# A change to a kernel

A Trainium2 kernel in raw Bass. Each change is traced through the code before it is run; then its result is given, and at the end why.

## The inputs

From the reference program:

~~~python
kernel_name = 'mk_flamingo_gated_d4_seqx_r4_d1a5c8'
~~~

The reference program's inputs, by name, type and shape:

~~~text
x: float32 [2, 1024, 256]
ctx_1024: float32 [2, 64, 256]
fside_BxS2_0: float32 [2, 64]
mask_BxSxS2_ik1: int32 [2, 1024, 64]
g_xattn: float32 [4]
g_ffn: float32 [4]
L0_xattn_Wq: float32 [256, 256]
L0_xattn_Wk: float32 [256, 256]
L0_xattn_Wv: float32 [256, 256]
L0_xattn_Wo: float32 [256, 256]
L0_ffn_Wg: float32 [8, 256]
L0_ffn_W1: float32 [8, 256, 1024]
L0_ffn_b1: float32 [8, 1024]
L0_ffn_W2: float32 [8, 1024, 256]
L0_ffn_b2: float32 [8, 256]
L1_xattn_Wq: float32 [256, 256]
L1_xattn_Wk: float32 [256, 256]
L1_xattn_Wv: float32 [256, 256]
L1_xattn_Wo: float32 [256, 256]
L1_ffn_ln1_w: float32 [256]
L1_ffn_ln2_w: float32 [256]
L1_ffn_Wq: float32 [256, 256]
L1_ffn_bq: float32 [256]
L1_ffn_Wk: float32 [256, 64]
L1_ffn_bk: float32 [64]
L1_ffn_Wv: float32 [256, 64]
L1_ffn_bv: float32 [64]
L1_ffn_qn_w: float32 [16]
L1_ffn_kn_w: float32 [16]
L1_ffn_Wg: float32 [16, 16]
L1_ffn_bg: float32 [16]
L1_ffn_Wo: float32 [256, 256]
L1_ffn_bo: float32 [256]
L1_ffn_Wr: float32 [256, 8]
L1_ffn_br: float32 [8]
L1_ffn_W1: float32 [8, 256, 1024]
L1_ffn_b1: float32 [8, 1024]
L1_ffn_W2: float32 [8, 512, 256]
L1_ffn_b2: float32 [8, 256]
L2_xattn_Wq: float32 [256, 256]
L2_xattn_bq: float32 [256]
L2_xattn_Wk: float32 [256, 256]
L2_xattn_bk: float32 [256]
L2_xattn_Wv: float32 [256, 256]
L2_xattn_bv: float32 [256]
L2_ffn_weight_q: int8 [256, 256]
L2_ffn_weight_scale: float32 [256]
L2_ffn_bias: float32 [256]
L3_xattn_ln_media_w: float32 [256]
L3_xattn_ln_media_b: float32 [256]
L3_xattn_ln_lat_w: float32 [256]
L3_xattn_ln_lat_b: float32 [256]
L3_xattn_Wq: float32 [256, 512]
L3_xattn_Wk: float32 [256, 512]
L3_xattn_Wv: float32 [256, 512]
L3_xattn_Wout: float32 [512, 256]
L3_ffn_gate_w: float32 [16, 256]
L3_ffn_w1: float32 [16, 128, 256]
L3_ffn_w2: float32 [16, 256, 128]
L3_ffn_sfc1: float32 [512, 256]
L3_ffn_sfc2: float32 [512, 256]
L3_ffn_sfc3: float32 [256, 512]
~~~

## The kernel

This version passes the check below. Parts that the changes do not touch are left out, as marked.

~~~python
from contextlib import ExitStack
import numpy as np
import concourse.bass as bass
from concourse import mybir
ALU = mybir.AluOpType
ACT = mybir.ActivationFunctionType
AX = mybir.AxisListType
F32 = mybir.dt.float32
F32R = mybir.dt.float32r
BF16 = mybir.dt.bfloat16
I32 = mybir.dt.int32
U32 = mybir.dt.uint32
I8 = mybir.dt.int8
NT = 16
CAP = 538
NB1, NB3 = 23, 47
RXA = 34 * 128
# ... lines 18 to 20 left out
SML = {}
# ... lines 22 to 37 left out
        self.sem, self.n = sem, 0
def settle(e, own, ins):
    own.n += 1
    ins.then_inc(own.sem, 1)
    e.wait_ge(own.sem, own.n)
# ... lines 43 to 55 left out
def build(nc, d, out):
    with ExitStack() as ctx:
# ... lines 58 to 60 left out
        psum = ctx.enter_context(nc.psum_tensor("psum", [128, 8, 512], F32))
        def sem(name):
            return ctx.enter_context(nc.semaphore(name))
        def sems(name, n):
            return [sem(f"{name}{i}") for i in range(n)]
# ... lines 66 to 68 left out
        xb0, yb0 = dram("xb0", RXA), dram("yb0", 8 * CAP)
        xb1, yb1 = dram("xb1", NB1 * 128), dram("yb1", NB1 * 128)
        xb3, yb3 = dram("xb3", NB3 * 128), dram("yb3", NB3 * 128)
        def view(off, *dims, mem=arena):
            n = int(np.prod(dims))
            v = mem[:, off:off + n]
            if len(dims) == 1:
                return v
            names = "abcdef"[:len(dims)]
            return v.rearrange(f"p ({' '.join(names)}) -> p {' '.join(names)}",
                               **{k: s for k, s in zip(names, dims)})
# ... lines 80 to 82 left out
        XN = view(4096, NT, 256)
        oXT, oAW, oW, oR, oC = 8192, 12288, 16384, 32768, 49152
        XT = view(oXT, 2, 2048)
        oS = oC + NCST
        cst = lambda n: view(oC + CST[n][0], CST[n][1])
        sml = lambda n: view(oS + SML[n][0], SML[n][1])
# ... lines 89 to 105 left out
        xn = lambda t: XN[:, t, :]
# ... lines 107 to 112 left out
        s_x, s_bn, s_rs, s_xn = sem("x_tile"), sem("bn_stats"), sem("rstd"), sem("xn_tile")
        s_tp, s_xt = sem("turned"), sem("xt_cols")
        def mm(e, o, l, r, start, stop):
            return e.matmul(o, l, r, start=start, stop=stop, skip_group_check=True)
# ... lines 117 to 119 left out
        def pool_rstd(e, n, t, eps=1e-5, scale=1.0):
            e.wait_ge(s_bn, n)
            settle(e, pool, e.tensor_scalar(VE[:, t:t + 1], MV[:, t, 1:2], scale, eps, ALU.mult, ALU.add))
            e.tensor_tensor(RS[:, t:t + 1], VE[:, t:t + 1], cst("nhalf")[:, 0:1], ALU.pow).then_inc(s_rs, 1)
        def dve_norm(e, n, t, src=xs):
            e.wait_ge(s_rs, n)
            e.tensor_scalar(xn(t), src(t), MV[:, t, 0:1], RS[:, t:t + 1], ALU.subtract, ALU.mult).then_inc(s_xn, 1)
# ... lines 127 to 133 left out
        def pe_turn(e, r, i, need, src=xn):
            pt = psum[:, 6 + i % 2, :].rearrange("p (t k q) -> p t k q", t=2, k=2)
            e.wait_ge(*need)
            if i >= 2:
                e.wait_ge(s_xt, 8 * r + r // 7 + i - 1)
            for t in range(2):
                for k in range(2):
                    m = e.transpose(pt[:, t, k, :], src(2 * i + t)[:, 128 * k:128 * k + 128], ident)
            m.then_inc(s_tp, 1)
        def act_turn(e, r, i, cols=None):
            pt = psum[:, 6 + i % 2, :].rearrange("p (t k q) -> p t k q", t=2, k=2)
            ov = XT[:, :, 256 * i:256 * i + 256].rearrange("p k (t q) -> p t k q", t=2)
            e.wait_ge(s_tp, 8 * r + r // 7 + i + 1)
            if cols is None:
                e.activation(ov, pt, ACT.Copy).then_inc(s_xt, 1)
            else:
                for k in range(2):
                    m = e.activation(ov[:, :, k, :], pt[:, :, k, :], ACT.Identity, bias=cols[1][:, k:k + 1],
                                     scale=cols[0][:, k:k + 1])
                m.then_inc(s_xt, 1)
# ... lines 154 to 199 left out
        VP = view(oR + 6144, 2, 8, 34)
# ... lines 201 to 205 left out
        ON = view(oXT, 2, 256)
# ... lines 207 to 221 left out
        s_pv, s_on, s_to, s_ot, s_wo = sem("values"), sem("o_normed"), sem("o_turned"), sem("o_kept"), sem("o_prod")
# ... lines 223 to 277 left out
        def dve_heads(e, L):
# ... lines 279 to 294 left out
            for h in range(2):
                for b in range(2):
                    ov = (VP if L else VP0)[64 * h:64 * h + 64, b, :, 16 * h:16 * h + 16]
# ... lines 298 to 304 left out
        def dve_normalise(e, L, t, bank):
# ... lines 306 to 309 left out
            ov = ON[:, t % 2, :].rearrange("p (q h c) -> p q h c", q=8, h=2)
# ... lines 311 to 430 left out
        def pe_xattn(e, L):
            pe_heads(e, L)
            B = 16 * L
            for i in range(NT + 5):
# ... lines 435 to 458 left out
                if 0 <= t < NT:
                    e.wait_ge(s_ea, 16 * (L - 1) + t + 1)
                    e.wait_ge(s_ed, 16 * (L - 1) + t + 1)
                    if t:
                        e.wait_ge(s_on, PVB[L] + t)
# ... lines 464 to 466 left out
        def act_xattn(e, L):
            act_heads(e, L)
            for i in range(NT + 4):
                t = i - 2
                if 0 <= t < NT:
# ... lines 472 to 474 left out
                    e.activation(EV[:, t % 2, 0:4, :], psum[:, 4, :].rearrange("p (q n) -> p q n", q=4),
                                 ACT.Copy).then_inc(s_ea, 1)
# ... lines 477 to 485 left out
        def dve_xattn(e, L):
# ... lines 487 to 490 left out
            for i in range(NT + 5):
# ... lines 492 to 516 left out
                if 0 <= t < NT:
                    dve_normalise(e, L, t, 6)
                    if L == 2:
                        e.wait_ge(s_on, PVB[L] + t + 1)
                        e.scalar_tensor_tensor(out=xs(t), in0=ON[:, t % 2, :], scalar=TG[:, L:L + 1], in1=xs(t),
                                               op0=ALU.mult, op1=ALU.add).then_inc(s_x, 1)
                        dve_next_norm(e, 2 * L + 1, t)
        def pool_xattn(e, L):
            pool_heads(e, L)
            lag = 5 if L == 1 else 3
            for i in range(1, NT + lag):
# ... lines 528 to 532 left out
                t = i - lag
                if 0 <= t < NT:
                    pool_rstd(e, 16 * (2 * L + 1) + t + 1, t)
        s_lg, s_gx, s_ge = sem("logits"), sem("gate_args"), sem("gate_exps")
        s_scan, s_rk, s_tot = sem("scanned"), sem("ranks"), sem("totals")
        s_slot, s_er, s_sct = sem("slots"), sem("block_experts"), sems("scattered", 3)
        s_gth = sems("gathered", 8)
        def pe_logits(e, r, t, PL, w, E):
            e.wait_ge(s_xt, 8 * r + r // 7 + t // 2 + 1)
            for k in range(2):
                m = mm(e, PL[:, t, :], XT[:, k, 128 * t:128 * t + 128], w[:, E * k:E * k + E], k == 0, k == 1)
            if t == NT - 1:
                m.then_inc(s_lg, 1)
        def pe_turn_logits(e, r, need, src, w, E):
            PL = psum[:, 0, 0:NT * E].rearrange("p (t e) -> p t e", t=NT)
            for i in range(9):
                if i < 8:
                    pe_turn(e, r, i, need(i), src)
                if i:
                    pe_logits(e, r, 2 * i - 2, PL, w, E)
                    pe_logits(e, r, 2 * i - 1, PL, w, E)
# ... lines 554 to 601 left out
        def dve_pick(e, OH, add, E, KT, o, dst):
# ... lines 603 to 606 left out
                settle(e, dve, e.tensor_tensor(TMP, TMP, OH, ALU.mult))
            else:
# ... lines 609 to 615 stand in the diff
        def pool_gather(e, buf, idx, col, dst, s):
            e.indirect_dma_start(dst, None, buf, bass.IndirectOffsetOnAxis(idx[:, col:col + 1], 0)).then_inc(s_gth[s], 16)
# ... lines 618 to 623 left out
        f0_IS, f0_IG = view(o + 16328, 32).bitcast(U32), f0_IDF[:, 0, :].bitcast(U32)
        W1P, W2P = rview(oW + 8192, 2, 2, 1024), rview(oW + 12288, 2, 8, 256)
        XP, HP = rview(oXT, 2, 2, CAP + 2), rview(o + 4160, 2, 8, CAP + 2)
        f0_B2, f0_Y = view(oXT + 2160, 2, 256), view(oXT + 2672, 3, 256)
        f0_Xg, f0_HF = view(o + 1600, 2, 5, 256), view(o + 12800, 2, CAP + 2)
# ... lines 629 to 634 left out
        s_f0b = sems("b2_in", 2)
        def raw_w1(x, k):
            return view(oW + 4096 * (x % 2), 2, 1024)[:, k]
        def raw_w2(x, h):
            return view(oW + 4096 * (x % 2) + 2048, 2, 1024)[:, h]
        def parts_w2(h):
            return tuple(w[:, 4 * h:4 * h + 4].rearrange("p f n -> p (f n)") for w in (W2P[:, 0], W2P[:, 1]))
        def act_hi(e, dst, src, sig):
            e.activation(dst, src, ACT.Copy).then_inc(sig, 1)
# ... lines 644 to 736 left out
        def act_ffn0(e):
# ... lines 738 to 749 left out
            for x in range(8):
                for f in range(8):
# ... lines 752 to 755 left out
                    e.activation(hf.rearrange("p (c n) -> p c n", c=2), psum[:, bk:bk + 2, 0:270], ACT.Gelu,
                                 bias=sml("b1c")[:, 8 * x + f:8 * x + f + 1]).then_inc(s_gelu, 1)
                    if f % 2 == 0:
# ... lines 759 to 761 left out
                        e.activation(HP[:, 0, f, :], hf, ACT.Copy).then_inc(s_ha, 1)
# ... lines 763 to 767 left out
        def dve_ffn0(e):
            PL = psum[:, 0, 0:128].rearrange("p (t e) -> p t e", t=NT)
# ... lines 770 to 786 left out
            e.tensor_copy(f0_IG, POS).then_inc(s_slot, 1)
# ... lines 788 to 796 left out
            e.wait_ge(s_slot, 1)
# ... lines 798 to 831 left out
            for t in range(NT):
                for k in range(2):
                    s = (2 * t + k) % 8
                    e.wait_ge(s_gth[s], 16 * (t // 4 + 1))
# ... lines 836 to 839 left out
                m.then_inc(s_x, 1)
                dve_next_norm(e, 2, t)
# ... lines 842 to 848 stand in the diff
            for t in range(NT + 3):
                if t < NT:
                    if t >= 4:
                        e.wait_ge(s_x, 16 + t - 3)
                    for k in range(2):
                        pool_gather(e, yb0, f0_IG, NT * k + t, f0_G[:, (2 * t + k) % 8, :], (2 * t + k) % 8)
                if t >= 3:
                    pool_rstd(e, 32 + t - 2, t - 3)
        def sp_ffn0(e):
            def load_w(x):
                e.wait_ge(s_w1d, 2 * (x - 1))
                e.wait_ge(s_w2d, 2 * (x - 1))
                e.dma_start(view(oW + 4096 * (x % 2), 4096), d["w0"][x]).then_inc(s_w0[x % 2], 16)
            def load_rows(x):
                if x >= 2:
                    e.wait_ge(s_tu, 3 * (x - 1))
                e.dma_start(f0_Xg[:, x % 2, 0:4, :], xb0[CAP * x:CAP * x + 512, :].rearrange(
                    "(a p) n -> p a n", p=128)).then_inc(s_rin[x % 2], 16)
                e.dma_start(f0_Xg[0:26, x % 2, 4, :], xb0[CAP * x + 512:CAP * x + CAP, :]).then_inc(s_rin[x % 2], 16)
# ... lines 868 to 873 left out
            e.wait_ge(s_sct[0], 16 * 32)
# ... lines 875 to 879 left out
            for x in range(8):
# ... lines 881 to 884 left out
                for a in range(5):
                    n = 128 if a < 4 else 26
                    e.wait_ge(s_yd, 5 * x + a + 1)
                    e.dma_start(yb0[CAP * x + 128 * a:CAP * x + 128 * a + n, :], f0_Y[0:n, ny % 3, :]).then_inc(
# ... lines 889 to 893 left out
            e.dma_start(view(oAW, 2048), d["aw"][2]).then_inc(s_aw[0], 16)
# ... lines 895 to 916 left out
        H2 = view(o + 8192, NT, 256)
# ... lines 918 to 921 left out
        f1_Lg, f1_SLOT, f1_SLI = view(f1_w + 256, NT, 8), view(f1_w + 2460, 16), view(f1_w + 2476, 16).bitcast(U32)
# ... lines 923 to 935 left out
        s_bin, s_wm, s_bh = sem("bias_in"), sem("moe_w_in"), sem("bias_parts")
# ... lines 937 to 940 left out
        def sp_ffn1(e):
            e.wait_ge(s_x, 48)
# ... lines 943 to 1204 left out
        def dve_ffn1(e):
# ... lines 1206 to 1306 left out
            for g in range(4):
                for t in range(4 * g, 4 * g + 4):
                    e.wait_ge(s_wo1, t + 1)
                    e.tensor_tensor(xn(t), psum[:, 2 + t % 4, 0:256], xn(t), ALU.add).then_inc(s_xa, 1)
                e.wait_ge(s_rs2, g + 2)
                for t in range(4 * g, 4 * g + 4):
                    e.tensor_scalar(H2[:, t, :], xn(t), RS2[:, t:t + 1], None, ALU.mult).then_inc(s_h2, 1)
# ... lines 1314 to 1319 left out
            PL = psum[:, 0, 0:128].rearrange("p (t e) -> p t e", t=NT)
# ... lines 1321 to 1328 left out
            e.sem_inc(s_slot, 1)
            e.sem_inc(s_er, 1)
            e.wait_ge(s_sct[1], 16 * 16)
# ... lines 1332 to 1344 left out
        def pool_ffn1(e):
            e.wait_ge(s_x, 48)
            settle(e, pool, e.memset(view(o + 10752, 1104), 0.0))
            e.memset(VX[:, :, :, 16:17], 1.0).then_inc(s_vx, 2)
            e.wait_ge(s_xn, 64)
# ... lines 1350 to 1354 left out
            rstd2(slice(0, NT), 1.0)
# ... lines 1356 to 1378 left out
            for g in range(4):
                for t in range(4 * g, 4 * g + 4):
                    e.wait_ge(s_xa, t + 1)
                    e.tensor_tensor(xn(t), xn(t), sml("bob"), ALU.add).then_inc(s_xb, 1)
                e.wait_ge(s_sm, 4 * g + 4)
# ... lines 1384 to 1390 stand in the diff
        m_W8, m_WB = view(q0, 128).bitcast(I32), view(q0 + 128, 2, 128).bitcast(BF16)
        m_AMX, m_XSC, m_INV, NMAG = view(q0 + 512, NT), view(q0 + 528, NT), view(q0 + 544, NT), view(q0 + 560, 1)
# ... lines 1393 to 1396 left out
        m_CN = view(oW + 14848, 256)
# ... lines 1398 to 1405 left out
        def sp_mid(e):
            e.wait_ge(s_bu, 2 * NB1)
# ... lines 1408 to 1410 left out
            e.dma_start(view(oW, 4096), d["w3a"]).then_inc(s_w3, 16)
        def dve_combine1(e, t):
            s = t % 8
            e.wait_ge(s_gth[s], 64 + 16 * (t // 8 + 1))
            settle(e, dve, e.tensor_tensor(m_G[:, s, :], m_G[:, s, :], xn(t), ALU.add))
            e.scalar_tensor_tensor(out=xs(t), in0=m_G[:, s, :], scalar=TG[:, 5:6], in1=xs(t), op0=ALU.mult,
                                   op1=ALU.add).then_inc(s_x, 1)
            e.wait_ge(s_x, 48 + t + 1)
            dve_stats(e, t)
        def dve_mid(e):
            e.wait_ge(s_bu, 2 * NB1)
# ... lines 1422 to 1429 left out
            e.tensor_scalar(m_CN, m_CN, MV[:, 15, 0:1], RS[:, 15:16], ALU.subtract, ALU.mult).then_inc(s_xn, 1)
# ... lines 1431 to 1438 left out
            for i in range(NT + 8):
                t = i - 6
                if 0 <= t < NT:
                    e.wait_ge(s_qbi, t + 1)
                    e.tensor_tensor(xs(t), m_V[:, t % 3, :], xs(t), ALU.add).then_inc(s_x, 1)
                    e.wait_ge(s_x, 64 + after8(t))
# ... lines 1445 to 1449 left out
                if 0 <= t < NT:
                    e.wait_ge(s_qm, t + 1)
                    if t >= 3:
                        e.wait_ge(s_x, 64 + after8(t - 3))
# ... lines 1454 to 1456 left out
                if 0 <= t < NT:
                    dve_norm(e, 81 + after2(t), t)
                    e.wait_ge(s_xn, 81 + after2(t))
# ... lines 1460 to 1464 left out
                    e.tensor_scalar(m_Q1[:, t % 3, :], xn(t), m_INV[:, t:t + 1], MAG, ALU.mult, ALU.add).then_inc(s_q1, 1)
                t = i - 3
                if 0 <= t < NT:
# ... lines 1468 to 1471 left out
                    e.tensor_tensor(m_ON[:, t % 2, :].rearrange("p (q h c) -> p q h c", q=8, h=2),
                                    pv[:, :, 0:32].rearrange("p q (h c) -> p q h c", h=2), bc(rc, 3, 16),
                                    ALU.mult).then_inc(s_on, 1)
                    e.wait_ge(s_on, PVB[2] + t + 1)
                    e.scalar_tensor_tensor(out=xs(t), in0=m_ON[:, t % 2, :], scalar=TG[:, 2:3], in1=xs(t), op0=ALU.mult,
                                           op1=ALU.add).then_inc(s_x, 1)
                    e.wait_ge(s_x, 64 + after2(t))
# ... lines 1479 to 1534 left out
        def act_turn6(e, i):
            pt = psum[:, 7, :].rearrange("p (t k q) -> p t k q", t=2, k=2)
            ov = XT[:, :, 256 * i:256 * i + 256].rearrange("p k (t q) -> p t k q", t=2)
# ... lines 1538 to 1541 left out
            m.then_inc(s_xt, 1)
        def pe_mid(e):
# ... lines 1544 to 1546 left out
            e.wait_ge(s_xt, 48)
            for i in range(NT + 9):
# ... lines 1549 to 1573 left out
                if 0 <= t < NT:
                    e.wait_ge(s_ea, 16 + t + 1)
                    if t:
                        e.wait_ge(s_on, PVB[2] + t)
# ... lines 1578 to 1591 left out
                if i == 17:
                    e.wait_ge(s_w3, 16)
                    e.wait_ge(s_xt, 52)
# ... lines 1595 to 1597 left out
        def act_mid(e):
            act_heads(e, 2)
            e.wait_ge(s_mk, 2)
            for i in range(NT + 9):
                t = i
                if t < NT:
# ... lines 1604 to 1606 left out
                    e.activation(SXA[:, t % 2, :], psum[:, 0:2, :].rearrange("p a n -> p (a n)"), ACT.Copy).then_inc(s_scp, 1)
# ... lines 1608 to 1614 left out
                if 0 <= t < NT:
# ... lines 1616 to 1618 left out
                    e.activation(EV[:, t % 2].rearrange("p q n -> p (q n)"), psum[:, 2:4, :].rearrange("p a n -> p (a n)"),
                                 ACT.Copy).then_inc(s_ea, 1)
                t = i - 4
                if 0 <= t < NT:
# ... lines 1623 to 1629 left out
                    e.activation(m_QTT[:, t % 3].rearrange("p k n -> p (k n)"), psum[:, 5, 0:128].bitcast(BF16),
                                 ACT.Copy).then_inc(s_qk, 1)
# ... lines 1632 to 1635 left out
        x3_WQ, x3_WK, x3_WV = view(oW, 2, 512), view(oW + 1024, 2, 512), view(oW + 2048, 2, 512)
        x3_WO, x3_CN, x3_CT = view(oW + 3072, 4, 256), m_CN, view(oCTX, 2, 128)
        x3_K1, x3_K2 = rview(o, 2, 2, 1088), rview(oW + 4096, 2, 2, 1088)
# ... lines 1639 to 1649 stand in the diff
        def side3(G, j):
            n = G // 2
            if j == 1 and G:
                return ("s", G - 1, 0)
            if j == 2 and G + 2 < 16:
# ... lines 1655 to 1662 stand in the diff
        SIDE3 = FIRST3 + [side3(G, j) for G in range(16) for j in range(9) if side3(G, j)] + [("s", 15, 0), ("o", 15, 0),
# ... lines 1664 to 1670 stand in the diff
        def block3(G):
            return G // 8, G // 2 % 4, G % 2
        def tiles3(G, i):
            t = 8 * (G // 8) + 4 * (G % 2) + 2 * i
            return t, t + 1
        def high3(a):
            return slice(64 * a, 64 * a + 64)
        def keys3(c):
            return slice(512 * c, 512 * c + 512 if c < 2 else 1088)
        def pe_side3(e, s):
            kind, a, c = s
            bk, was = SIDE3_BANK[s], SIDE3_WAS[s]
            if was is not None:
                if was[0] == "o":
                    e.wait_ge(s_x, 96 + tiles3(was[1], was[2])[1] + 1)
                else:
                    if was[0] in "kqm":
# ... lines 1688 to 1693 stand in the diff
            if kind == "k":
                n = 512 if c < 2 else 64
                for k in range(2):
                    m = mm(e, psum[:, bk, 0:n], x3_WK[:, k, 128 * p:128 * p + 128], src[:, k, :], k == 0, k == 1)
            elif kind == "v":
                for x in range(4 if c < 2 else 1):
                    for k in range(2):
                        m = mm(e, psum[0:rows, bk, 128 * x:128 * x + 128], src[:, k, rows * x:rows * x + rows],
                               x3_WV[:, k, 128 * p:128 * p + 128], k == 0, k == 1)
            elif kind == "q":
                b, p, h = block3(a)
                for k in range(2):
                    m = mm(e, psum[:, bk, :], x3_WQ[:, k, 128 * p:128 * p + 128],
                           XT[:, k, 1024 * b + 512 * h:1024 * b + 512 * h + 512], k == 0, k == 1)
            elif kind == "m":
                e.wait_ge(s_mx, 48 + a + 1)
                for t in range(4):
                    m = mm(e, psum[0:65, bk, 128 * t:128 * t + 128], x3_NM[:, t, :], ident, True, True)
            elif kind == "s":
                e.wait_ge(s_pa, 8 * a + 8)
                for x in range(2):
                    m = mm(e, psum[64 * x:64 * x + 64, bk, :], ones[:, 0:64], x3_AC[:, a % 2, x, :], True, True)
            else:
# ... lines 1717 to 1723 stand in the diff
            kind, a, c = s
            if kind == "o":
                return
            bk = SIDE3_BANK[s]
            e.wait_ge(s_mi, SIDE3_AT[s] + 1)
            if kind == "k":
                for x in range(2):
                    e.activation(x3_K1[high3(x), a % 2, x, keys3(c)], psum[high3(x), bk, 0:512 if c < 2 else 64],
                                 ACT.Copy).then_inc(s_mo, 1)
                for x in range(2):
                    e.wait_ge(s_mo, SIDE3_KEPT[s] - 3 + x)
                    e.activation(x3_K1[high3(1 - x), a % 2, x, keys3(c)], x3_K1[high3(x), a % 2, x, keys3(c)],
                                 ACT.Copy).then_inc(s_mo, 1)
            elif kind == "v":
                if c < 2:
                    m = e.activation(x3_VF[:, a % 2, 4 * c:4 * c + 4, :].rearrange("p x n -> p (x n)"), psum[:, bk, :],
                                     ACT.Copy)
                else:
                    m = e.activation(x3_VF[0:64, a % 2, 8, :], psum[0:64, bk, 0:128], ACT.Copy)
                m.then_inc(s_mo, 1)
            elif kind == "q":
                for x in range(2):
                    e.activation(x3_Q1[high3(x), a % 3, x, :], psum[high3(x), bk, :], ACT.Copy).then_inc(s_mo, 1)
                for x in range(2):
                    e.wait_ge(s_mo, SIDE3_KEPT[s] - 3 + x)
                    e.activation(x3_Q2[high3(x), a % 3, x, :], x3_Q1[high3(x), a % 3, x, :], ACT.Copy).then_inc(s_mo, 1)
            elif kind == "m":
# ... lines 1751 to 1757 stand in the diff
            bk = SIDE3_BANK[s]
            if kind in "kq":
                for x in range(2):
                    r = high3(x)
                    e.wait_ge(s_mo, SIDE3_KEPT[s] - 3 + x)
# ... lines 1763 to 1771 left out
            elif kind == "o":
                e.wait_ge(s_mi, SIDE3_AT[s] + 1)
                for y, t in enumerate(tiles3(a, c)):
                    e.scalar_tensor_tensor(out=xs(t), in0=psum[:, bk, 256 * y:256 * y + 256], scalar=TG[:, 3:4], in1=xs(t),
                                           op0=ALU.mult, op1=ALU.add).then_inc(s_x, 1)
                for t in tiles3(a, c):
                    e.wait_ge(s_x, 96 + t + 1)
# ... lines 1779 to 1788 left out
        def pe_rough3(e, G, i):
            n, (bk, at) = G // 2, rough3(G, i)
            if at % 17 == 0:
                e.wait_ge(s_lo3, SIDE3_LOW["q", G, 0])
                e.wait_ge(s_mo, SIDE3_KEPT["k", n, 1 if G == 0 else 2])
# ... lines 1794 to 1799 left out
            if i == 0:
                if G == 0:
                    e.wait_ge(s_mo, SIDE3_KEPT["k", 0, 2])
# ... lines 1803 to 1826 left out
        def pe_scores3(e, G, j):
# ... lines 1828 to 1833 left out
            if j == 0:
                e.wait_ge(s_mo, SIDE3_KEPT["m", G, 0])
                e.wait_ge(s_lo3, SIDE3_LOW["m", G, 0])
            for a in range(2):
                r = slice(0, 65 if a == 0 else 128)
                m = mm(e, psum[0:rows, 2 * (g % 2) + a, :], x3_K2[r, n % 2, a, kt], x3_Q2[r, G % 3, a, :], False, True)
            m.then_inc(s_sc, 1)
        def pe_values3(e, G, j):
            n, g, rows = G // 2, 9 * G + j, 128 if j < 8 else 64
            e.wait_ge(s_ex, 48 + g + 1)
            if j == 0 and G:
                e.wait_ge(s_oc, G)
# ... lines 1846 to 1856 left out
            e.activation(x3_P[0:rows, g % 4].rearrange("p a n -> p (a n)"),
                         psum[0:rows, bk:bk + 2, :].rearrange("p a n -> p (a n)"), ACT.Exp, scale=0.125).then_inc(s_ex, 1)
# ... lines 1859 to 1876 stand in the diff
            e.wait_ge(s_ex, 48 + g + 1)
            if j == 1:
# ... lines 1879 to 1885 left out
        def sp_xattn3(e):
            e.wait_ge(s_xt, 57)
# ... lines 1888 to 1894 stand in the diff
            for k in range(2):
                m = e.transpose(psum[:, 5, 128 * k:128 * k + 128], x3_CN[:, 128 * k:128 * k + 128], ident)
            m.then_inc(s_tp, 1)
            e.wait_ge(s_xt, 57)
            pe_side3(e, FIRST3[6])
            pe_side3(e, FIRST3[7])
            for r in rough_order3(0):
                pe_rough3(e, 0, r)
            pe_side3(e, FIRST3[8])
            e.wait_ge(s_mo, SIDE3_KEPT[FIRST3[7]])
            e.wait_ge(s_lo3, SIDE3_LOW[FIRST3[7]])
            e.wait_ge(s_one, 1)
            for G in range(16):
                for j in range(9):
# ... lines 1909 to 1915 left out
                    if side3(G, j):
                        pe_side3(e, side3(G, j))
# ... lines 1918 to 1927 stand in the diff
                m = e.activation(x3_CT[:, k, :], psum[:, 5, 128 * k:128 * k + 128], ACT.Identity,
                                 bias=sml("mbc")[:, k:k + 1], scale=sml("mwc")[:, k:k + 1])
            m.then_inc(s_xt, 1)
            for s in FIRST3[6:]:
                act_side3(e, s)
            for G in range(16):
                for j in range(9):
                    act_weigh3(e, G, j)
                    if j == 1 and G:
# ... lines 1937 to 1944 stand in the diff
            for i, r in enumerate(rough_order3(0)):
                dve_rough3(e, 0, r)
# ... lines 1947 to 1950 left out
            for G in range(16):
                for j in range(9):
# ... lines 1953 to 1956 left out
                    if side3(G, j):
                        dve_side3(e, side3(G, j))
# ... lines 1959 to 1968 stand in the diff
            e.wait_ge(s_x, 96)
            e.wait_ge(s_xt, 57)
            for n in range(2):
                settle(e, pool, e.tensor_scalar(x3_K2[0:64, n, 1, :], bc(ones[0:64, 0], 1, 1088), 0.0, None, ALU.mult))
                settle(e, pool, e.tensor_copy(x3_K2[64:65, n, 0, :], bc(ones[64:65, 0], 1, 1088)))
                settle(e, pool, e.tensor_copy(x3_K2[0:1, n, 1, :], bc(ones[0:1, 0], 1, 1088)))
# ... lines 1975 to 1987 stand in the diff
        f3_HS = view(o, 4, 2048)
        f3_w = o + 8192
        f3_Lg, f3_W12 = view(f3_w + 3200, NT, 16), view(f3_w + 3456, 2, NT)
        f3_GW = view(oT + 378, 16)
        f3_SLOT, f3_SLI = view(f3_w + 3488, 32), view(f3_w + 3520, 32).bitcast(U32)
        f3_S1 = view(f3_w + 3600, 2, 512)
        f3_q = f3_w + 4624
        f3_XG, f3_XGT, f3_H = view(f3_q, 4, 256), view(f3_q + 1024, 3, 2, 128), view(f3_q + 1792, 2, 128)
        f3_HTT, f3_Y, f3_SGM = view(f3_q + 2048, 2, 128), view(f3_q + 2304, 3, 256), view(f3_q + 3072, 2, 128)
        f3_G = view(oW + 4096, 32, 256)
        s_sg, s_hs = sem("shared_gate"), sem("shared_h")
        RIN3, ROUT3 = (320, 304, 0, 0), (416, 384, 208)
        def sp_ffn3(e):
            def load(j):
                if j >= 4:
                    e.wait_ge(s_bt, 23 + j - 3)
                e.dma_start(f3_XG[:, j % 4, :], xb3[128 * j:128 * j + 128, :]).then_inc(s_rin[j % 4], 16)
            e.wait_ge(s_sct[2], 16 * 32)
            for j in range(4):
                load(j)
            for j in range(NB3 + 2):
                if j + 4 < NB3:
# ... lines 2010 to 2014 left out
        def pe_shared(e, c):
            for f in range(4):
                n = 4 * c + f
                b1 = 2 * (n % 2) + 2
                e.wait_ge(s_xt, 57 + 2 * c + 2)
# ... lines 2020 to 2053 left out
            for t in range(4 * c, 4 * c + 4):
                dve_shared_down(e, t)
        def dve_experts(e, t):
            e.wait_ge(s_yd, 40 + t + 1)
            for k in range(2):
                e.wait_ge(s_gth[(2 * t + k) % 8], 96 + 16 * (t // 4 + 1))
                m = e.scalar_tensor_tensor(out=xs(t), in0=f3_G[:, 2 * t + k, :], scalar=f3_W12[:, k, t:t + 1], in1=xs(t),
                                           op0=ALU.mult, op1=ALU.add)
                if k == 0:
# ... lines 2063 to 2069 stand in the diff
            e.wait_ge(s_er, 2)
            for c in range(2):
# ... lines 2072 to 2079 left out
            def up(j):
# ... lines 2081 to 2084 left out
                for k in range(2):
                    m = mm(e, psum[:, 2 + j % 2, 0:128], f3_XGT[:, j % 3, k, :],
                           f3_W1[:, bass.ds(regs[j], 1), k, :].rearrange("p e n -> p (e n)"), k == 0, k == 1)
# ... lines 2088 to 2093 left out
            def down(j):
                e.wait_ge(s_ba, 23 + j + 1)
                e.wait_ge(s_bo, 23 + j - 1) if j >= 2 else e.wait_ge(s_yd, 48)
                mm(e, psum[:, 6 + j % 2, 0:256], f3_HTT[:, j % 2, :],
                   f3_W2[:, bass.ds(regs[j], 1), :].rearrange("p e n -> p (e n)"), True, True).then_inc(s_bd, 1)
            regs = {}
# ... lines 2100 to 2106 stand in the diff
                if j + 2 < NB3:
                    turn(j + 2)
                if 1 <= j <= NB3:
# ... lines 2110 to 2112 left out
            e.wait_ge(s_bh_, 23 + NB3)
            e.wait_ge(s_ba, 23 + NB3)
            e.wait_ge(s_bo, 23 + NB3)
# ... lines 2116 to 2123 stand in the diff
                act_shared(e, c)
            def keep(j):
# ... lines 2126 to 2128 left out
                e.activation(f3_XGT[:, j % 3, :, :].rearrange("p k n -> p (k n)"), psum[:, j % 2, 0:256],
                             ACT.Copy).then_inc(s_bx, 1)
            keep(0)
            keep(1)
            for j in range(NB3 + 2):
                if j < NB3:
# ... lines 2135 to 2138 left out
                if j + 2 < NB3:
                    keep(j + 2)
                if j >= 2:
# ... lines 2142 to 2144 left out
                        e.wait_ge(s_rout[y % 3], ROUT3[y % 3] + 16 * (y // 3))
                    e.activation(f3_Y[:, y % 3, :], psum[:, 6 + y % 2, 0:256], ACT.Copy).then_inc(s_bo, 1)
# ... lines 2147 to 2158 stand in the diff
            e.wait_ge(s_ge, 3)
            settle(e, dve, e.tensor_scalar(f3_W12[:, 0, :], f3_GW, 1.0, None, ALU.add))
            settle(e, dve, e.reciprocal(f3_W12[:, 0, :], f3_W12[:, 0, :]))
            settle(e, dve, e.tensor_scalar(f3_W12[:, 0, :], f3_W12[:, 0, :], TG[:, 7:8], None, ALU.mult))
            e.tensor_tensor(f3_W12[:, 1, :], f3_W12[:, 0, :], f3_GW, ALU.mult)
            V1 = dve_blocks(e, 2, 16, NB3, f3_w)
            e.sem_inc(s_er, 1)
            e.wait_ge(s_rk, 3)
            dve_pick(e, OH, V1, 16, 32, f3_w, f3_SLOT)
            settle(e, dve, e.tensor_copy(f3_SLI, f3_SLOT))
            e.sem_inc(s_slot, 1)
            for c in range(2):
                dve_shared(e, c)
            for j in range(NB3 + 1):
                if j < NB3:
# ... lines 2174 to 2192 left out
            for t in range(12, NT):
                dve_experts(e, t)
# ... lines 2195 to 2209 stand in the diff
            for t in range(NT):
                if STAGES == 8:
                    e.wait_ge(s_fx, t + 1)
                else:
                    e.wait_ge(s_x, 16 * (STAGES - 1) + t + 1)
# ... lines 2215 to 2401 left out
~~~

## The check

Each version is built for the chip and then run in the instruction-level simulator with its race detector on. The run must end, and the outputs must be finite and agree with the reference within bounds. A version can fail by a data race, a semaphore race, a deadlock, NaN or inf, wrong values, a read of memory that it has not written, or a refusal by the build. The simulator fills memory that was never written with NaN and refuses most reads of bytes that still belong to an earlier tile. The race detector takes semaphore waits and drains, with what follows from them, as order. Queue order serves between TensorE's matmuls and transposes, except in the row-tile case below; on another engine it does not order a compute instruction's write after an earlier compute instruction's read, whatever the distance. It also counts as data races, when nothing orders them, two engines on one PSUM bank and 32-partition quadrant, reads included; two matmuls from different row tiles of one tiling mode into one bank and quadrant; and two Pool instructions in which different Q7 cores both read or both write the same 16 partitions, the cores being counted from each operand's start partition. A wait on an engine's compute instruction covers its earlier compute instructions. Most reads of SBUF or PSUM bytes last written under another tensor's name are refused, padding included.

## Change 1, to the kernel above

~~~diff
--- before.py
+++ after.py
@@ -609,7 +609,7 @@
                 settle(e, dve, e.tensor_tensor(TMP, R, OH, ALU.mult))
             settle(e, dve, e.tensor_reduce(dst, TMP.rearrange("p e k -> p k e"), AX.X, ALU.add))
         def pool_scatter(e, n, buf, src, idx, cols, bound):
-            for c in range(cols):
+            for c in cols:
                 e.indirect_dma_start(
                     buf, bass.IndirectOffsetOnAxis(idx[:, c:c + 1], 0), src(c % NT), None,
                     bounds_check=bound, oob_is_err=False).then_inc(s_sct[n], 16)
@@ -842,7 +842,7 @@
         def pool_ffn0(e):
             e.wait_ge(s_slot, 1)
             e.wait_ge(s_zero, N_ZERO)
-            pool_scatter(e, 0, xb0, xn, f0_IS, 32, 8 * CAP - 1)
+            pool_scatter(e, 0, xb0, xn, f0_IS, range(32), 8 * CAP - 1)
             for s in range(3):
                 e.wait_ge(s_rout[s], 16 * len(range(s, 40, 3)))
             e.wait_ge(s_dn, 40)
@@ -1384,7 +1384,7 @@
                 rstd2(slice(4 * g, 4 * g + 4), 1.0 / 256)
             e.wait_ge(s_slot, 2)
             e.wait_ge(s_h2, NT)
-            pool_scatter(e, 1, xb1, lambda t: H2[:, t, :], f1_SLI, 16, NB1 * 128 - 1)
+            pool_scatter(e, 1, xb1, lambda t: H2[:, t, :], f1_SLI, range(16), NB1 * 128 - 1)
         q0 = oW + 8192
         m_G, m_AM = view(oW + 4096, 8, 256), view(oW + 6144, 512).bitcast(BF16).rearrange("p (t l) -> p t l", t=NT)
         m_MI, m_ON = view(oW + 6656, 1024).bitcast(I32), view(oW + 7680, 2, 256)
@@ -1639,11 +1639,13 @@
         x3_Q1, x3_Q2 = rview(o + 4352, 3, 2, 512), rview(oAW, 3, 2, 512)
         x3_VF, x3_P, x3_AC = view(o + 7424, 2, 9, 128), view(o + 9728, 4, 2, 512), view(o + 13824, 2, 2, 512)
         x3_MX, x3_M1, x3_NM = view(o + 15872, 4, 2, 3), view(o + 15896, 4, 2), view(o + 15904, 4, 65)
-        x3_SM, x3_RC, x3_OE = view(oAW + 3072, 512), view(oAW + 3584, 512), view(4096, 4, 1024)
+        x3_SM, x3_RC = view(oAW + 3072, 512), view(oAW + 3584, 512)
+        x3_OE = [view(oW + 8448 + 1024 * p, 1024) for p in range(3)] + [view(oW + 15360, 1024)]
         s_mi, s_mo, s_lo3 = sem("side_made"), sem("side_kept"), sem("low_parts")
         s_one = sem("ones_rows")
         s_am, s_ar = sem("rough_scores"), sem("rough_maxima")
         s_pa, s_oc = sem("keys_summed"), sem("values_kept")
+        s_rc3 = sem("divisors_made")
         FIRST3 = [("k", 0, 0), ("k", 0, 1), ("q", 0, 0), ("v", 0, 0), ("v", 0, 1), ("q", 1, 0), ("k", 0, 2), ("v", 0, 2),
                   ("m", 0, 0)]
         FIRST_BANK3 = (0, 1, 2, 3, 0, 1, 7, 4, 7)
@@ -1655,8 +1657,8 @@
                 return ("q", G + 2, 0)
             if 3 <= j <= 5 and n + 1 < 8:
                 return ("v" if G % 2 else "k", n + 1, j - 3)
-            if 6 <= j <= 7 and G >= 7 and (G - 1) // 2 % 4 == 3:
-                return ("o", G - 1, j - 6)
+            if 6 <= j <= 7 and G in (8, 9, 15):
+                return ("o", G - 1 if G == 15 else G - 2, j - 6)
             if j == 8 and G + 1 < 16:
                 return ("m", G + 1, 0)
             return None
@@ -1664,7 +1666,7 @@
                                                                                                ("o", 15, 1)]
         SIDE3_AT = {s: i for i, s in enumerate(SIDE3)}
         SIDE3_BANK = {s: FIRST_BANK3[i] if i < 9 else 7 for i, s in enumerate(SIDE3)}
-        SIDE3_BANK["o", 15, 1] = 5
+        SIDE3_BANK["o", 15, 0], SIDE3_BANK["o", 15, 1] = 0, 1
         SIDE3_WAS = {s: next((x for x in SIDE3[:i][::-1] if SIDE3_BANK[x] == SIDE3_BANK[s]), None) for i, s in enumerate(SIDE3)}
         SIDE3_KEPT = {s: sum({"k": 4, "q": 4, "o": 0}.get(x[0], 1) for x in SIDE3[:i + 1]) for i, s in enumerate(SIDE3)}
         SIDE3_LOW = {s: sum({"k": 2, "q": 2, "m": 1}.get(x[0], 0) for x in SIDE3[:i + 1]) for i, s in enumerate(SIDE3)}
@@ -1688,6 +1690,8 @@
                         e.wait_ge(s_lo3, SIDE3_LOW[was])
                     if was[0] in "vms":
                         e.wait_ge(s_mo, SIDE3_KEPT[was])
+            if s == ("o", 14, 0):
+                e.wait_ge(s_xt, 61)
             if kind in "kv":
                 b, p, rows = a // 4, a % 4, 128 if c < 2 else 64
                 src = XT[:, :, 1024 * b + 512 * c:1024 * b + 512 * c + 512] if c < 2 else x3_CT[:, :, 64 * b:64 * b + 64]
@@ -1717,7 +1721,7 @@
                 e.wait_ge(s_on, 40 + a + 1 + (c if a == 15 else 0))
                 for y, t in enumerate(tiles3(a, c)):
                     for p in range(4):
-                        m = mm(e, psum[:, bk, 256 * y:256 * y + 256], x3_OE[:, p, 128 * (t % 8):128 * (t % 8) + 128],
+                        m = mm(e, psum[:, bk, 256 * y:256 * y + 256], x3_OE[p][:, 128 * (t % 8):128 * (t % 8) + 128],
                                x3_WO[:, p, :], p == 0, p == 3)
             m.then_inc(s_mi, 1)
         def act_side3(e, s):
@@ -1751,7 +1755,7 @@
                 e.activation(x3_Q2[0:64, a % 3, 1, :], psum[0:64, bk, :], ACT.Copy).then_inc(s_mo, 1)
             else:
                 if a:
-                    e.wait_ge(s_on, 40 + a)
+                    e.wait_ge(s_rc3, 4 * a)
                 e.activation(x3_SM, psum[:, bk, :], ACT.Copy).then_inc(s_mo, 1)
         def dve_side3(e, s):
             kind, a, c = s
@@ -1859,18 +1863,31 @@
         def act_values3(e, G):
             b, p, h = block3(G)
             e.wait_ge(s_pv, 40 + 9 * G + 9)
-            e.activation(x3_OE[:, p, 512 * h:512 * h + 512], psum[:, 4, :], ACT.Copy).then_inc(s_oc, 1)
-        def dve_divide3(e, G, i):
-            b, p, h = block3(G)
+            e.activation(x3_OE[p][:, 512 * h:512 * h + 512], psum[:, 4, :], ACT.Copy).then_inc(s_oc, 1)
+        def quarters3(G, j):
+            if G == 15:
+                return [0, 1] if j == 2 else [2] if j == 3 else [3] if j == 4 else []
+            if G % 2:
+                return [j - 3] if 3 <= j <= 6 else []
+            return [0] if j == 5 else [1, 2] if j == 6 else [3] if j == 7 else []
+        def dve_divisors3(e, G, i):
             if i == 0:
                 e.wait_ge(s_mo, SIDE3_KEPT["s", G, 0])
-            m = e.reciprocal(x3_RC[:, 128 * i:128 * i + 128], x3_SM[:, 128 * i:128 * i + 128])
-            if i == 3 or (G, i) == (15, 1):
-                c = slice(0, 512) if G < 15 else slice(128 * i - 128, 128 * i + 128)
-                settle(e, dve, m)
-                e.wait_ge(s_oc, G + 1)
-                ov = x3_OE[:, p, 512 * h + c.start:512 * h + c.stop]
-                e.tensor_tensor(ov, ov, x3_RC[:, c], ALU.mult).then_inc(s_on, 1)
+                if G:
+                    e.wait_ge(s_on, 40 + G)
+            e.reciprocal(x3_RC[:, 128 * i:128 * i + 128], x3_SM[:, 128 * i:128 * i + 128]).then_inc(s_rc3, 1)
+        def pool_divide3(e, G):
+            b, p, h = block3(G)
+            e.wait_ge(s_rc3, 4 * G + 4)
+            e.wait_ge(s_oc, G + 1)
+            ov = x3_OE[p][:, 512 * h:512 * h + 512]
+            e.tensor_tensor(ov, ov, x3_RC, ALU.mult).then_inc(s_on, 1)
+        def dve_divide3(e, G, c):
+            b, p, h = block3(G)
+            e.wait_ge(s_rc3, 4 * G + c.stop // 128)
+            e.wait_ge(s_oc, G + 1)
+            ov = x3_OE[p][:, 512 * h + c.start:512 * h + c.stop]
+            e.tensor_tensor(ov, ov, x3_RC[:, c], ALU.mult).then_inc(s_on, 1)
         def pool_sum3(e, G, j):
             g, rows = 9 * G + j, 128 if j < 8 else 64
             ac = x3_AC[0:rows, G % 2]
@@ -1888,7 +1905,18 @@
             e.wait_ge(s_x, 96)
             e.dma_start(view(oW + 12288, 3072), d["w3b"][:, 8192:8192 + 3072]).then_inc(s_w3, 16)
             e.wait_ge(s_sc, 48 + 144)
-            e.dma_start(view(oW + 4096, 8192), d["w3b"][:, 0:8192]).then_inc(s_wm, 16)
+            e.dma_start(view(oW + 4096, 4096), d["w3b"][:, 0:4096]).then_inc(s_wm, 16)
+            e.wait_ge(s_x, 112)
+            e.dma_start(view(oW + 8192, 4096), d["w3b"][:, 4096:8192]).then_inc(s_wm, 16)
+        PL3 = psum[:, 5, 0:256].rearrange("p (t e) -> p t e", t=NT)
+        def pe_next3(e, i):
+            if i in (1, 5):
+                e.wait_ge(s_mo, SIDE3_KEPT["s", 14 if i == 1 else 15, 0])
+            if i < 8:
+                pe_turn(e, 7, i, (s_xn, 113 + 2 * i + 2))
+            if i:
+                pe_logits(e, 7, 2 * i - 2, PL3, sml("wg3"), 16)
+                pe_logits(e, 7, 2 * i - 1, PL3, sml("wg3"), 16)
         def pe_xattn3(e):
             e.wait_ge(s_xn, 65)
             e.wait_ge(s_x, 96)
@@ -1918,10 +1946,17 @@
                     if j < 8 and G + 1 < 16:
                         for i in rough_step3(j):
                             pe_rough3(e, G + 1, i)
+                    if G == 15 and 2 <= j <= 5:
+                        pe_next3(e, j - 2)
             pe_values3(e, 15, 7)
             pe_values3(e, 15, 8)
-            for s in SIDE3[-3:]:
-                pe_side3(e, s)
+            pe_next3(e, 4)
+            pe_side3(e, SIDE3[-3])
+            pe_next3(e, 5)
+            pe_side3(e, SIDE3[-2])
+            pe_side3(e, SIDE3[-1])
+            for i in range(6, 9):
+                pe_next3(e, i)
         def act_xattn3(e):
             e.wait_ge(s_tp, 57)
             for k in range(2):
@@ -1937,8 +1972,13 @@
                         act_values3(e, G - 1)
                     if side3(G, j):
                         act_side3(e, side3(G, j))
+                    if G == 15 and 2 <= j <= 5:
+                        act_turn(e, 7, j - 2)
             act_values3(e, 15)
+            act_turn(e, 7, 4)
             act_side3(e, SIDE3[-3])
+            for i in range(5, 8):
+                act_turn(e, 7, i)
         def dve_xattn3(e):
             e.wait_ge(s_x, 96)
             e.memset(x3_NM, 0.0)
@@ -1959,10 +1999,19 @@
                     if j < 8 and G + 1 < 16:
                         for i in rough_step3(j):
                             dve_rough3(e, G + 1, i)
-                    if 2 <= j <= 5 and G:
-                        dve_divide3(e, G - 1, j - 2)
-            for i in range(4):
-                dve_divide3(e, 15, i)
+                    if G:
+                        for i in quarters3(G, j):
+                            dve_divisors3(e, G - 1, i)
+                    if (G, j) == (15, 4):
+                        dve_divide3(e, 14, slice(0, 512))
+                    if G in (9, 11) and 2 <= j <= 5:
+                        dve_norm(e, 113 + 2 * (G - 9) + j - 1, 2 * (G - 9) + j - 2)
+            for t in range(8, 12):
+                dve_norm(e, 113 + t + 1, t)
+            for i in range(2):
+                dve_divisors3(e, 15, 2 * i)
+                dve_divisors3(e, 15, 2 * i + 1)
+                dve_divide3(e, 15, slice(256 * i, 256 * i + 256))
             for s in SIDE3[-2:]:
                 dve_side3(e, s)
         def pool_xattn3(e):
@@ -1975,13 +2024,18 @@
             e.sem_inc(s_one, 1)
             for G in range(16):
                 for j in range(1, 9):
+                    if (G, j) == (15, 8):
+                        for t in tiles3(14, 0):
+                            pool_rstd(e, 113 + t + 1, t)
                     pool_sum3(e, G, j)
-                if G in (7, 8, 15):
+                    if 1 <= G < 15 and j == 7:
+                        pool_divide3(e, G - 1)
+                if G in (8, 9):
                     for i in range(2):
-                        for t in tiles3(G - 1, i):
+                        for t in tiles3(G - 2, i):
                             pool_rstd(e, 113 + t + 1, t)
-            for i in range(2):
-                for t in tiles3(15, i):
+            for a, i in ((14, 1), (15, 0), (15, 1)):
+                for t in tiles3(a, i):
                     pool_rstd(e, 113 + t + 1, t)
         f3_W1, f3_W2 = view(oW + 4096, 16, 2, 128), view(oW + 8192, 16, 256)
         f3_F1, f3_F2, f3_F3 = view(oW + 12288, 2, 512), view(oW + 13312, 2, 512), view(oW + 14336, 4, 256)
@@ -2063,7 +2117,6 @@
                     settle(e, dve, m)
             m.then_inc(s_fx, 1)
         def pe_ffn3(e):
-            pe_turn_logits(e, 7, lambda i: (s_xn, 113 + 2 * i + 2), xn, sml("wg3"), 16)
             pe_ranks(e, 3, 16, 32, f3_w)
             pe_totals(e, 16, 32, f3_w)
             e.wait_ge(s_w3, 32)
@@ -2100,7 +2153,7 @@
             e.wait_ge(s_hs, 8)
             turn(0)
             turn(1)
-            e.wait_ge(s_wm, 192)
+            e.wait_ge(s_wm, 208)
             for j in range(NB3 + 2):
                 if j < NB3:
                     up(j)
@@ -2116,8 +2169,6 @@
             for c in range(2, 4):
                 pe_shared(e, c)
         def act_ffn3(e):
-            for i in range(8):
-                act_turn(e, 7, i)
             e.wait_ge(s_gx, 3)
             e.activation(f3_GW, f3_GW, ACT.Exp).then_inc(s_ge, 1)
             for c in range(2):
@@ -2147,12 +2198,10 @@
             for c in range(2, 4):
                 act_shared(e, c)
         def dve_ffn3(e):
-            e.wait_ge(s_x, 112)
-            for t in range(NT):
+            for t in range(12, NT):
                 dve_norm(e, 113 + t + 1, t)
-            PL = psum[:, 0, 0:256].rearrange("p (t e) -> p t e", t=NT)
             e.wait_ge(s_lg, 3)
-            settle(e, dve, e.tensor_copy(f3_Lg, PL))
+            settle(e, dve, e.tensor_copy(f3_Lg, PL3))
             OH, M_, MI = dve_top(e, f3_Lg, 16, 2, f3_w)
             e.tensor_tensor(f3_GW, M_[:, 1, :], M_[:, 0, :], ALU.subtract).then_inc(s_gx, 1)
             dve_scan(e, OH, 16, 32, f3_w)
@@ -2195,15 +2244,19 @@
         def pool_ffn3(e):
             e.wait_ge(s_slot, 3)
             e.wait_ge(s_xn, 113 + NT)
-            pool_scatter(e, 2, xb3, xn, f3_SLI, 32, NB3 * 128 - 1)
+            for c in range(32):
+                if c >= 4:
+                    e.wait_ge(s_sct[2], 16 * (c - 3))
+                pool_scatter(e, 2, xb3, xn, f3_SLI, [c], NB3 * 128 - 1)
             e.wait_ge(s_bu, 46 + NB3)
             e.wait_ge(s_bd, 23 + NB3)
             for s in range(3):
                 e.wait_ge(s_rout[s], ROUT3[s] + 16 * len(range(s, NB3, 3)))
             for t in range(NT):
                 for k in range(2):
-                    if t >= 4:
-                        e.wait_ge(s_gth[(2 * t + k) % 8], 96 + 16 * (t // 4))
+                    n = 2 * t + k - 4
+                    if n >= 0:
+                        e.wait_ge(s_gth[n % 8], 96 + 16 * (n // 8 + 1))
                     pool_gather(e, yb3, f3_SLI, NT * k + t, f3_G[:, 2 * t + k, :], (2 * t + k) % 8)
         s_out = sem("out")
         def sp_end(e):
~~~

### Trace

1. The diff in order, no judgement:
 - `pool_scatter` takes an iterable of columns. Callers pass `range(32)`, `range(16)` and later `[c]`.
 - `x3_OE` moves from word 4096 (the `XN` words) to oW+8448, +9472, +10496 and +15360.
 - New semaphore `s_rc3`.
 - `side3` puts "o" at G in (8, 9, 15), for blocks 6, 7 and 14. The last two "o" go to banks 0 and 1.
 - `pe_side3` waits `s_xt` 61 before ("o",14,0). `act_side3` for "s" waits `s_rc3`.
 - `dve_divide3` is split into `dve_divisors3`, `pool_divide3` and a DVE multiply.
 - SP splits the w3b load in two, and `s_wm` ends at 208.
 - `pe_next3` moves the turns and logits into stage 3 (`PL3`, bank 5; turns in banks 6 and 7).
 - Norms move earlier, as do the rstds of tiles 8 and 9. The removed blocks are in `pe_ffn3`, `act_ffn3` and `dve_ffn3`.
 - `pool_ffn3` throttles the scatters on `s_sct[2]` and the gathers on `s_gth`.

2. Do the new OE words collide with anything? K2 is 2·2·1088 = 4352 words: oW+4096 to oW+8448. OE[0..2] run from 8448 to 11520. `m_CN` is 14848 to 15104, the w3b part is 12288 to 15360, and OE[3] is 15360 to 16384, where oR begins. No overlap. The mid-stage tenants end with `s_x` 96, which PE waits for. ACT's first write waits for `s_pv` from PE after that.

3. Is OE reused too soon in the second batch? G=8 gives p=0, h=0, which overwrites G=0's columns. Their reader is o6, with tiles 0..3 (columns 0..511), on PE at (8,6) and (8,7). `act_values3(8)` waits for `s_pv` 40+72+9, set by the later values(8,8), and a wait on that instruction covers the earlier ones. For G=9 the reader o7 is at (9,6) and (9,7), and values(9,8) comes later. Ordered.

4. Divisors. For G=0, quarters at (1,3..6) raise `s_rc3` to 4. `pool_divide3(0)` at (1,7) waits for 4 and `s_oc` 1, then raises `s_on` to 41. `dve_divisors3(1,0)` waits for `s_on` 41 before overwriting `x3_RC`. ACT's next sum copy waits for `s_rc3` 4. Pool does blocks 0..13, so `s_on` is 54; `dve_divisors3(14,0)` waits for 54, and the DVE multiply at (15,4) gives 55. The halves of 15 give 56 and 57, as "o" waits for (40+a+1+c). `dve_divide3(15, 0:256)` waits for `s_rc3` 62, after two quarters. Pool touches only SBUF, from partition 0, so the operands are legal. The two producers of `s_on` are ordered by the wait for 54.

5. Could the early norms hang? Tiles 0..3 get statistics from o6 at G=8, Pool's rstd follows that G, and DVE norms them at G=9 with counts 114..117. Tiles 4..7 use o7, then G=11 with 118..121. Pool's rstd of 8, 9 at (15,8) needs o14,0 from (15,6), which needs `s_on` 55 from (15,4) and `s_xt` 61 from ACT's turn at (15,5). None of these needs Pool's sum (15,8). Afterwards PE does turn 4 (`s_xn` 123), then "s" 15, then turn 5 (125). DVE norms 8..11 before needing "s" 15; Pool gives rstd 10, 11 without PE's "s". ACT issues values, turn 4, "s" 15, turn 5 in the matching order. Turns 6 and 7 follow o15 on PE. No cycle.

6. Banks. Turn 0 uses bank 6; rough work for G=15 ended before "m" 15, which waited for `s_mx` 64. Turn 1 uses bank 7 and waits for the "s" 14 copy. o14,0 takes bank 7 after `s_xt` 61 = 57+4, so turn 3 is copied out. "s" 15 follows o14,1 through `s_x` 108. Turn 5 waits for "s" 15 kept. o15 in banks 0 and 1 follows scores g=142, whose exp `pe_values3(15,7)` waited for (`s_ex` 191). `PL3` in bank 5 has no other user then, and each tile's two matmuls are adjacent, so a later start flag breaks no open sum. XT's last q and v reads precede the turns on PE, and ACT waits for `s_tp`.

7. Weights. The first half lands at oW+4096..8192 after `s_sc` 192, with K2 read. The second half waits for `s_x` 112, after every "o" read of OE. With 176 before, the two give 208, the full total PE waits for. That closes. Removing `e.wait_ge(s_x, 112)` from DVE is covered by DVE's own waits in the "o" branch.

8. The gathers: n = 2t+k−4, first trip t=2, k=0 waits `s_gth[0]` ≥ 112. Last, t=15, k=1: n=27, `s_gth[3]` ≥ 96+64 = 160. Each semaphore has one gather in flight, because n+8 is issued after n was waited for. Unambiguous.

9. The scatters: `e.wait_ge(s_sct[2], 16 * (c - 3))`, with every scatter doing `.then_inc(s_sct[n], 16)` on the same `s_sct[2]`. c=0..3 issue with no wait, so 64 increments are pending. At c=4 the wait is for 16. Must these 16 come from scatter 0? Nothing orders the completions of scatters 0..3. The Trainium skill's DMA page says engines finish independently, that two DMAs in flight on one semaphore let such a wait pass on the later one's early completions, and advises one semaphore per in-flight slot. At c=16 the wait is for 208 with scatters 12..15 possibly in flight; at c=31 it is 448 of 496 issued. All 28 waits have this form.

10. Does some other line order them? The four share only Pool's queue, and the same page says that queue does not order completion. The earlier calls `range(32)` and `range(16)` have no intermediate wait; SP waits for `16 * 32`, the total, which is unambiguous. The printed per-slot semaphores (`s_gth`, `s_rin`, `s_rout`) are not used in this manner. No data depends on the partial wait, so values stay right, yet different increments can meet it.

11. Weighing: buffers, banks, counts and engine orders close on the printed lines. The left-out `pe_ranks` lines are not judged. The remaining fault is the partial wait on `s_sct[2]` with four scatters in flight, present on every schedule. The forecast is a semaphore race; the residual doubt is whether the detector treats one Pool queue's DMA increments as ordered.

Verdict before the run: it fails with a semaphore race (chance of passing: 27 in 100).

### Result

The version failed with a semaphore race.

~~~text
SemaphoreRace: Pool (I-22820) waits for semaphore $161 scattered2 >= 16, which can be met by Pool (I-22808) (incremented it to 16) and also by Pool (I-22817) (incremented it to 64): on hardware the wait may pass after either.
~~~

## Trying a fix

Step 9 found it: I-22820 is the `c == 4` wait, and I-22808 and I-22817 reach 16 and 64 as scatters 0 and 3. A repair must wait only for everything issued; waiting `16 * c` at every fourth column does so and keeps the `s_sct[2]` total of 512.

~~~diff
--- before.py
+++ after.py
@@ -2246,6 +2246,6 @@
             e.wait_ge(s_xn, 113 + NT)
             for c in range(32):
-                if c >= 4:
-                    e.wait_ge(s_sct[2], 16 * (c - 3))
+                if c and c % 4 == 0:
+                    e.wait_ge(s_sct[2], 16 * c)
                 pool_scatter(e, 2, xb3, xn, f3_SLI, [c], NB3 * 128 - 1)
             e.wait_ge(s_bu, 46 + NB3)
~~~

At columns 4, 8, up to 28 the wait asks for all 16 * c increments issued so far, so no other set can meet it, and later scatters are ordered after it. At most four remain in flight, and SP still waits for 512. No semaphore or count changes, so a deadlock is unlikely. The main risk is a second fault in the moved stage 3 work or the left-out lines that the first message hid. Chance of passing: 77 in 100.

The patched version passed the check.

The pass confirms that the partial wait was the fault and that no second one shows in the simulator; the patched version was not run on a chip. It cures the fault. It gives up the sliding window: column 4 now waits for scatters 1 to 3 as well as 0. "A repair must wait only for everything issued" is too strong, since one semaphore per slot would also do. No printed line shows another place to mend.

## Why change 1 failed

The rule is in the message and in the Trainium skill's DMA page: engines finish independently, and two DMAs in flight on one semaphore can satisfy a wait meant for the first. The passing kernel issued the same 32 scatters with no intermediate wait, and only SP waited, for their whole total. That wait also stands in the failing version, so on a chip an early pass merely loosens the throttle; no printed read relies on it.

The trace in hindsight. Step 9 decided it; its 28 waits, its 208 at c=16 and its 448 of 496 at c=31 recount correctly. Step 10 rightly found no ordering line and noted that SP's full-total wait is sound. The result settles step 11's doubt: increments from one Pool queue are not taken as ordered. Step 6's claims that rough work had ended and that bank 5 "has no other user then" rest partly on left-out rough-score lines; the patched version leaves that arrangement as it was, so its pass lends them support in the simulator. The trace named no second fault.

To carry over. When a throttle is added between DMAs that share one semaphore, look at each partial wait for increments that it does not count. Such an increment is safe when it is ordered after the wait, or after the increments that the wait counted; it races when it is ordered after neither. A wait for everything issued so far, with later DMAs issued after that wait, meets this rule, and so does one semaphore per in-flight slot.
